# A change to a kernel

A Trainium2 kernel in raw Bass. Each change is traced through the code before it is run; then its result is given, and at the end why.

## The inputs

From the reference program:

~~~python
kernel_name = 'mk_seq_postln_d4_jaxref_r8_10c649'
~~~

The reference program's inputs, by name, type and shape:

~~~text
L0_attn_x: float32 [2, 512, 256]
L0_attn_wq: float32 [256, 256]
L0_attn_wk: float32 [256, 256]
L0_attn_wv: float32 [256, 256]
L0_attn_wu: float32 [256, 256]
L0_attn_wo: float32 [256, 256]
L0_ffn_Wg: float32 [8, 256, 256]
L0_ffn_Wu: float32 [8, 256, 256]
L0_ffn_Wd: float32 [8, 256, 256]
L0_ffn_Ga: float32 [2, 256, 64]
L0_ffn_Gb: float32 [2, 64, 256]
L0_ffn_Ua: float32 [2, 256, 64]
L0_ffn_Ub: float32 [2, 64, 256]
L0_ffn_Da: float32 [2, 256, 64]
L0_ffn_Db: float32 [2, 64, 256]
L0_ffn_Wr: float32 [256, 8]
L0_ffn_temperature: float32 [1]
L1_attn_w_q: float32 [256, 2048]
L1_attn_w_kv: float32 [256, 1024]
L1_attn_w_dense: float32 [2048, 256]
L1_ffn_wg: float32 [32, 256]
L1_ffn_w1: float32 [32, 256, 96]
L1_ffn_v1: float32 [32, 256, 96]
L1_ffn_w2: float32 [32, 96, 256]
L2_attn_W_kvD: float32 [64, 256]
L2_attn_W_qD: float32 [64, 256]
L2_attn_W_kU: float32 [128, 64]
L2_attn_W_vU: float32 [256, 64]
L2_attn_W_qU: float32 [128, 64]
L2_attn_W_rk: float32 [128, 256]
L2_attn_W_rq: float32 [128, 64]
L2_attn_W_o: float32 [256, 256]
L2_ffn_w_up_q: int32 [1024, 256]
L2_ffn_w_up_scale: float32 [1024, 4]
L2_ffn_b_up: float32 [1024]
L2_ffn_w_up_lora_a: float32 [256, 16]
L2_ffn_w_up_lora_b: float32 [16, 1024]
L2_ffn_w_down_q: int32 [256, 1024]
L2_ffn_w_down_scale: float32 [256, 16]
L2_ffn_b_down: float32 [256]
L2_ffn_w_down_lora_a: float32 [1024, 16]
L2_ffn_w_down_lora_b: float32 [16, 256]
L3_attn_Wq: float32 [256, 2048]
L3_attn_Wk: float32 [256, 2048]
L3_attn_Wv: float32 [256, 2048]
L3_attn_Wo: float32 [2048, 256]
L3_attn_lambda_q1: float32 [64]
L3_attn_lambda_k1: float32 [64]
L3_attn_lambda_q2: float32 [64]
L3_attn_lambda_k2: float32 [64]
L3_attn_gn_weight: float32 [2048]
L3_attn_gn_bias: float32 [2048]
L3_ffn_w1: float32 [704, 256]
L3_ffn_w2: float32 [704, 256]
L3_ffn_w3: float32 [256, 704]
~~~

## The kernel

This version passes the check below. Parts that the changes do not touch are left out, as marked.

~~~python
import math
from contextlib import ExitStack
import concourse.bass as bass
from concourse import mybir
P = 128
F32 = mybir.dt.float32
BF16 = mybir.dt.bfloat16
I32 = mybir.dt.int32
F32R = mybir.dt.float32r
ALU = mybir.AluOpType
ACT = mybir.ActivationFunctionType
AX = mybir.AxisListType
D = 256
NT = 8
T = NT * P
DC = D // P
BATCH = 2
SEQ = T // BATCH
HALF = 512
# ... lines 20 to 51 left out
    def sb(self, name, shape, dt=F32):
        return self.stack.enter_context(self.nc.sbuf_tensor(f"{self.name}_{name}", shape, dt))
# ... lines 54 to 70 left out
def finish_layer(nc, env, name, nk, hidden, w, out=None, exact_w=False, whole=True):
    bank, x_tok, x_feat = env.bank, env.x_tok, env.x_feat
    with Stage(nc, name) as st:
        h_hi, h_lo = (st.sb(f"h_{n}", [P, 2, T], F32R) for n in ("hi", "lo"))
# ... lines 75 to 135 left out
        def _(dve):
# ... lines 137 to 160 left out
            if out is None:
                for j in range(4):
                    half, c = j // 2, j % 2
                    cols = slice(half * HALF, (half + 1) * HALF)
                    dve.wait_ge(copied, copies * (j + 1))
                    nc.vector.tensor_tensor(env.x_lo[:, c, cols], x_feat[:, c, cols] if whole else bank[j],
                                            env.x_hi[:, c, cols].bitcast(F32), ALU.subtract)
        @block.scalar
        def _(act):
# ... lines 170 to 182 left out
            if out is None:
                for j in range(4):
                    half, c = j // 2, j % 2
                    cols = slice(half * HALF, (half + 1) * HALF)
                    act.wait_ge(transposed, j + 1)
                    if whole:
                        nc.scalar.activation(x_feat[:, c, cols], bank[j], ACT.Copy).then_inc(copied, 1)
                    nc.scalar.activation(env.x_hi[:, c, cols], bank[j], ACT.Copy).then_inc(copied, 1)
# ... lines 191 to 200 left out
def linear_attention(nc, env):
    bank, x_tok, ident, src = env.bank, env.x_tok, env.ident, env.src
    HEADS, HD = 16, 16
    names = ["L0_attn_wq", "L0_attn_wk", "L0_attn_wv", "L0_attn_wu", "L0_attn_wo"]
    with Stage(nc, "linatt") as st:
# ... lines 206 to 208 left out
        q_feat = st.sb("q_feat", [P, DC, T])
# ... lines 210 to 214 left out
        o_feat = st.sb("o_feat", [P, DC, T])
# ... lines 216 to 219 left out
        with ExitStack() as inner:
# ... lines 221 to 263 left out
            def _(pe):
# ... lines 265 to 292 left out
                x_parts = lambda c, cols: (env.x_hi[:, c, cols], env.x_lo[:, c, cols])
                w_parts = lambda c, cols: (w_hi[:, c, cols], w_lo[:, c, cols])
# ... lines 295 to 375 left out
            def _(dve):
# ... lines 377 to 379 left out
                for job, (hi, lo, c, cols) in enumerate(parts):
                    dve.wait_ge(t_copied_act, job + 1)
                    nc.vector.tensor_tensor(lo[:, c, cols], bank[job % 4], hi[:, c, cols].bitcast(F32), ALU.subtract).then_inc(t_low_made, 1)
# ... lines 383 to 420 left out
class GatedExperts:
# ... lines 422 to 484 left out
    def tensor_program(self, pe, groups, selector, w_bcast, before_first):
        nc, env = self.nc, self.env
        def turn(i, first, last):
            for q in range(2 * self.CH):
# ... lines 489 to 493 left out
                for half in range(2):
                    cols = slice(half * HALF, (half + 1) * HALF)
# ... lines 496 to 499 left out
                    for k, made in ((0, self.gate_made), (1, self.up_made)):
                        for c in range(DC):
                            mm = product3(nc, env.bank[3 * half + k], (self.w_hi[:, cs, k, c], self.w_lo[:, cs, k, c]),
                                          (env.x_hi[:, c, cols], env.x_lo[:, c, cols]), start=c == 0, stop=c == DC - 1)
# ... lines 504 to 511 left out
def golden_experts(nc, env):
    bank, x_feat, ident, src = env.bank, env.x_feat, env.ident, env.src
    E, F, R, NL = 8, 256, 64, 2
# ... lines 515 to 517 left out
    with Stage(nc, "golden") as st:
# ... lines 519 to 521 left out
        before = st.sb("before", [P, E, E])
# ... lines 523 to 529 left out
        w_rows = st.sb("w_rows", [E * 3, T], BF16)
        w_bcast = st.sb("w_bcast", [3, E, T], BF16)
        hidden = st.sb("hidden", [P, E * FC, T])
# ... lines 533 to 543 left out
        with ExitStack() as inner:
# ... lines 545 to 639 left out
            def _(dve):
# ... lines 641 to 665 left out
                other = fallback[:].unsqueeze(2).to_broadcast([P, NT, E, E])
                steps.add(nc.vector.tensor_tensor(pair[:], other, mine, ALU.is_gt))
                steps.do(dve, nc.vector.tensor_tensor(pair_eq[:], other, mine, ALU.is_equal))
# ... lines 669 to 690 left out
def causal_transposes(nc, env, probs, made):
    for b, chunks in CAUSAL_BANKS:
        for kt, at in chunks:
            for qt in range(kt, QT):
                last = nc.tensor.transpose(env.bank[b][:, at + (qt - kt) * P:at + (qt - kt + 1) * P],
                                           probs(qt)[:, kt * P:(kt + 1) * P], env.ident[:])
        last.then_inc(made, 1)
def grouped_attention(nc, env):
    bank, x_feat, src = env.bank, env.x_feat, env.src
# ... lines 700 to 706 left out
    with Stage(nc, "gqa") as st:
# ... lines 708 to 714 left out
        q_feat = st.sb("q_feat", [P, HPG, T])
        k_feat = st.sb("k_feat", [P, T])
# ... lines 717 to 719 left out
        ctx = st.sb("ctx", [P, HEADS, T])
# ... lines 721 to 723 left out
        with ExitStack() as inner:
# ... lines 725 to 731 left out
            zeroed, w_rounded, w_split = sem("zeroed"), sem("w_rounded"), sem("w_split")
# ... lines 733 to 750 left out
            def _(pool):
                nc.gpsimd.memset(zeros[:], 0.0).then_inc(zeroed, 1)
                pool.wait_ge(zeroed, 1)
# ... lines 754 to 765 left out
            def _(pe):
                def project(g, j):
                    kind, h, half = jobs[j]
                    cols = slice(half * HALF, (half + 1) * HALF)
# ... lines 770 to 778 left out
                    else:
                        w_hi, w_lo = (wk_hi, wk_lo) if kind == "k" else (wq_hi, wq_lo)
                        for c in range(DC):
                            last = product3(nc, out, (w_hi[:, c, h * HD:(h + 1) * HD], w_lo[:, c, h * HD:(h + 1) * HD]),
                                            (env.x_hi[:, c, cols], env.x_lo[:, c, cols]), start=c == 0, stop=c == DC - 1)
# ... lines 784 to 822 left out
            def _(act):
                def read_projection(g, j):
                    kind, h, half = jobs[j]
                    cols = slice(half * HALF, (half + 1) * HALF)
                    act.wait_ge(proj_made, g * JOBS + (j + 1))
                    if kind == "q":
                        read = nc.scalar.activation(q_feat[:, h, cols], job_bank(j), ACT.Copy, scale=SCALE)
                    elif kind == "k":
                        read = nc.scalar.activation(k_feat[:, cols], job_bank(j), ACT.Copy)
# ... lines 832 to 891 left out
def top8_experts(nc, env):
    bank, x_feat, ident, src = env.bank, env.x_feat, env.ident, env.src
    E, F = 32, 96
# ... lines 895 to 899 left out
    with Stage(nc, "top8") as st:
        down_w = st.sb("down_w", [P, GROUPS * CH, D])
        hidden = st.sb("hidden", [P, GROUPS * CH, T])
        with Stage(nc, "top8_work") as work:
# ... lines 904 to 908 left out
            w_rows = work.sb("w_rows", [E * 3, T], BF16)
            w_bcast = work.sb("w_bcast", [ROWS, GROUPS, T], BF16)
# ... lines 911 to 1008 left out
def latent_attention(nc, env):
    bank, x_feat, ident, src = env.bank, env.x_feat, env.ident, env.src
# ... lines 1011 to 1023 left out
    with Stage(nc, "mla") as st:
# ... lines 1025 to 1027 left out
        ctx = st.sb("ctx", [P, CHUNKS, T])
        with Stage(nc, "mla_proj") as pr:
# ... lines 1030 to 1036 left out
            latent = pr.sb("latent", [P, T])
# ... lines 1038 to 1044 left out
            zeroed, high_made, split_made, copied = pr.sem("zeroed"), pr.sem("high_made"), pr.sem("split_made"), pr.sem("copied")
# ... lines 1046 to 1132 left out
            def _(pool):
                nc.gpsimd.memset(o_pad[:], 0.0).then_inc(zeroed, 1)
                pool.wait_ge(zeroed, 1)
# ... lines 1136 to 1138 left out
                nc.gpsimd.memset(v_pad[:], 0.0).then_inc(zeroed, 1)
                pool.wait_ge(zeroed, 2)
# ... lines 1141 to 1170 left out
        with Stage(nc, "mla_att") as at:
            qk_pair = at.sb("qk_pair", [P, NT, 2, P])
            v_pair = at.sb("v_pair", [P, 2, NT, PAIR * PAD])
            qk_feat = at.sb("qk_feat", [P, 2, 2, T], F32R)
            probs = at.sb("probs", [P, 2, QT, SEQ])
            probs_t = at.sb("probs_t", [P, QT, SEQ])
            neg_max = at.sb("neg_max", [P, 2, QT])
            row_sum = at.sb("row_sum", [P, 2, QT])
            inv_sum = at.sb("inv_sum", [P, 2, QT])
            qk_staged, feat_made, feat_read = (at.sem(n) for n in ("qk_staged", "feat_made", "feat_read"))
            v_staged = [at.sem("v_staged0"), at.sem("v_staged1")]
            scores_made, maxed, exped = at.sem("scores_made"), at.sem("maxed"), at.sem("exped")
            inverted, probs_ready = at.sem("inverted"), at.sem("probs_ready")
            t_made, t_read_act, t_read_dve = at.sem("t_made"), at.sem("t_read_act"), at.sem("t_read_dve")
            ctx_made, ctx_read = at.sem("ctx_made"), at.sem("ctx_read")
            block = at.stack.enter_context(nc.Block())
# ... lines 1187 to 1343 left out
def four_bit_ffn(nc, env):
    bank, x_tok, ident, src = env.bank, env.x_tok, env.ident, env.src
# ... lines 1346 to 1348 left out
    with Stage(nc, "q4") as st:
        up_hi, up_lo = (st.sb(f"up_{n}", [P, DC, H], F32R) for n in ("hi", "lo"))
        down_t = st.sb("down_t", [P, HC, D])
        hidden = st.sb("hidden", [P, HC, T])
# ... lines 1353 to 1367 left out
        with ExitStack() as inner:
# ... lines 1369 to 1405 left out
            def _(pe):
                pe.wait_ge(small_loaded, 6 * 16)
                for c in range(DC):
                    nc.tensor.transpose(bank[4][0:R, c * P:(c + 1) * P], up_a[:, c, :], ident[:])
                nc.tensor.transpose(bank[4][:, D:D + HC], b_rows[:], ident[0:HC, 0:HC]).then_inc(at_made, 1)
                for c in range(HC):
                    last = nc.tensor.transpose(bank[5 + c // 4][0:R, (c % 4) * P:(c % 4 + 1) * P], down_a[:, c, :], ident[:])
                last.then_inc(at_made, 1)
                pe.wait_ge(at_read, 4)
                pe.wait_ge(dequantised, 1)
                for c in range(DC):
                    for hh in range(2):
                        b = 2 * c + hh
                        nc.tensor.matmul(bank[b][:], up_at[:, c * P:(c + 1) * P], up_b[:, hh * 512:(hh + 1) * 512], start=True, stop=False)
                        for i in range(4):
                            last = nc.tensor.matmul(bank[b][:, i * P:(i + 1) * P], up_nat[:, 4 * hh + i, c * P:(c + 1) * P],
                                                    ident[:], start=False, stop=i == 3)
                        last.then_inc(w_made, 1)
                pe.wait_ge(dequantised, 2)
                for j in range(4):
                    pe.wait_ge(up_split, j + 1)
                    for i in range(2):
                        hc, cols = 2 * j + i, bank[j][:, i * D:(i + 1) * D]
                        nc.tensor.matmul(cols, down_at[:, hc * P:(hc + 1) * P], down_b[:], start=True, stop=False)
                        for c in range(DC):
                            last = nc.tensor.matmul(cols[:, c * P:(c + 1) * P], down_nat[:, c, hc * P:(hc + 1) * P],
                                                    ident[:], start=False, stop=c == DC - 1)
                    last.then_inc(w_made, 1)
                for j in range(2 * HC):
                    hc, half = j // 2, j % 2
                    if j >= 4:
                        pe.wait_ge(hidden_read, j - 3)
                    for c in range(DC):
                        unit, cols = slice(hc * P, (hc + 1) * P), slice(half * HALF, (half + 1) * HALF)
                        last = product3(nc, bank[4 + j % 4][:], (up_hi[:, c, unit], up_lo[:, c, unit]),
                                        (env.x_hi[:, c, cols], env.x_lo[:, c, cols]), start=c == 0, stop=c == 1)
                    last.then_inc(hidden_made, 1)
            @block.scalar
            def _(act):
                act.wait_ge(at_made, 1)
                nc.scalar.activation(up_at[:], bank[4][0:R, 0:D], ACT.Copy).then_inc(at_read, 1)
                nc.scalar.activation(b_up[:], bank[4][:, D:D + HC], ACT.Copy).then_inc(at_read, 1)
                act.wait_ge(at_made, 2)
                for i in range(2):
                    nc.scalar.activation(down_at[:, i * 512:(i + 1) * 512], bank[5 + i][0:R, :], ACT.Copy).then_inc(at_read, 1)
                for j in range(8):
                    act.wait_ge(w_made, j + 1)
                    dst = up_hi[:, j // 2, (j % 2) * 512:(j % 2 + 1) * 512] if j < 4 else \
                        down_t[:, 2 * (j - 4):2 * (j - 4) + 2, :].rearrange("p c d -> p (c d)")
                    nc.scalar.activation(dst, bank[j % 4][:], ACT.Copy).then_inc(w_read, 1)
                act.wait_ge(at_read, 4)
                for j in range(2 * HC):
                    hc, half = j // 2, j % 2
                    act.wait_ge(hidden_made, j + 1)
                    nc.scalar.activation(hidden[:, hc, half * HALF:(half + 1) * HALF], bank[4 + j % 4][:], ACT.Relu,
                                         bias=b_up[:, hc:hc + 1]).then_inc(hidden_read, 1)
        finish_layer(nc, env, "fin5", HC, hidden, down_t, out=env.out if env.last == 6 else None)
def differential_attention(nc, env):
    bank, psum, x_feat, ident, src = env.bank, env.psum, env.x_feat, env.ident, env.src
    HEADS, DH = 16, 64
    HD = 2 * DH
    LAMBDA_INIT = 0.8
    SCALE = 1.0 / math.sqrt(DH)
    PAIRS = HEADS // 2
    TURN = 4
    PROJ = 3
    dram = {n: src[f"L3_attn_W{n}"].rearrange("(c p) e -> p c e", p=P) for n in "qkv"}
    with Stage(nc, "diff") as st:
        gn_rows = st.sb("gn_rows", [HEADS, 2, HD])
        gn = st.sb("gn", [P, 2, HEADS])
        ctx_tok = st.sb("ctx_tok", [P, NT, HEADS, HD])
        stats = st.sb("stats", [P, HEADS, NT, 6])
        gn_loaded = st.sem("gn_loaded")
        with Stage(nc, "diff_att") as at:
            lam_in = at.sb("lam_in", [P, 4, DH])
            lam_prod = at.sb("lam_prod", [P, 2, DH])
            lam_dot = at.sb("lam_dot", [P, 2])
            neg_lam = at.sb("neg_lam", [P, 1])
            w = at.sb("w", [P, 2, 3, DC, HD])
            w_hi, w_lo = (at.sb(f"w_{n}", [P, 2, 2, DC, HD], F32R) for n in ("hi", "lo"))
# ... lines 1486 to 1492 stand in the diff
            mixed_t = at.sb("mixed_t", [P, 2, QT, SEQ])
            neg_max = at.sb("neg_max", [P, QT, 2])
            row_sum = at.sb("row_sum", [P, QT, 2])
            inv_sum = at.sb("inv_sum", [P, TURN, QT, 2])
            ratio = at.sb("ratio", [P, QT])
            sem = at.sem
            lam_loaded, lam_steps, lam_exped = sem("lam_loaded"), sem("lam_steps"), sem("lam_exped")
            w_loaded = [sem("w_loaded0"), sem("w_loaded1")]
            zeroed, w_rounded, w_split = sem("zeroed"), sem("w_rounded"), sem("w_split")
            proj_made, v_read = sem("proj_made"), sem("v_read")
            k_high_made, k_low_made, k_copied = sem("k_high_made"), sem("k_low_made"), sem("k_copied")
            q_high_made, q_low_made = sem("q_high_made"), sem("q_low_made")
            scores_made, maxed, exped = sem("scores_made"), sem("maxed"), sem("exped")
            inverted, ratioed, mixed_made = sem("inverted"), sem("ratioed"), sem("mixed_made")
            t_made, t_read = sem("t_made"), sem("t_read")
            ctx_made, ctx_read, stats_made = sem("ctx_made"), sem("ctx_read"), sem("stats_made")
            block = at.stack.enter_context(nc.Block())
            high = [slice(0, DH), slice(DH, P)]
            other = [slice(DH, P), slice(0, DH)]
            @block.sync
            def _(sp):
                def load(h, slot):
                    for j, n in enumerate("kqv"):
                        sp.dma_start(w[:, slot, j], dram[n][:, :, bass.ts(h, HD)]).then_inc(w_loaded[slot], 16)
                load(0, 0)
                load(1, 1)
                for i, n in enumerate(("q1", "k1", "q2", "k2")):
                    sp.dma_start(lam_in[:, i], src[f"L3_attn_lambda_{n}"].partition_broadcast(P)).then_inc(lam_loaded, 16)
                sp.dma_start(gn_rows[:, 0], src["L3_attn_gn_weight"].rearrange("(h p) -> h p", p=P)).then_inc(gn_loaded, 16)
                sp.dma_start(gn_rows[:, 1], src["L3_attn_gn_bias"].rearrange("(h p) -> h p", p=P)).then_inc(gn_loaded, 16)
                with sp.Fori(0, PAIRS - 1) as i:
                    for slot in range(2):
                        sp.wait_ge(proj_made, i * (4 * PROJ) + (slot + 1) * 2 * PROJ)
                        load(i * 2 + (slot + 2), slot)
                sp.wait_ge(gn_loaded, 32)
            @block.gpsimd
            def _(pool):
                def split(head, slot, loaded):
                    pool.wait_ge(w_loaded[slot], loaded)
                    nc.gpsimd.tensor_tensor(w_hi[:, slot], w[:, slot, 0:2], zeros[:], ALU.add).then_inc(w_rounded, 1)
                    pool.wait_ge(w_rounded, head + 1)
# ... lines 1534 to 1540 stand in the diff
                    for slot in range(2):
                        pool.wait_ge(proj_made, i * (4 * PROJ) + (slot + 1) * 2 * PROJ)
                        split(i * 2 + (slot + 2), slot, i * 48 + 96)
            @block.tensor
            def _(pe):
                def project(unit, u, j):
                    slot, half = (u // 2) % 2, u % 2
                    cols = slice(half * HALF, (half + 1) * HALF)
                    if j == 0 and (not isinstance(unit, int) or unit):
                        pe.wait_ge(q_low_made, unit)
                    elif j == 1:
                        pe.wait_ge(k_low_made, unit + 1)
                    elif j == 2:
                        pe.wait_ge(v_read, unit + 1)
                    if j != 1:
                        for c in range(DC):
                            last = product3(nc, bank[7], (w_hi[:, slot, j // 2, c], w_lo[:, slot, j // 2, c]),
                                            (env.x_hi[:, c, cols], env.x_lo[:, c, cols]), start=c == 0, stop=c == DC - 1)
                    else:
                        for k in range(4):
                            t = 4 * half + k
                            for c in range(DC):
                                last = nc.tensor.matmul(bank[7][:, k * P:(k + 1) * P], x_feat[:, c, t * P:(t + 1) * P],
                                                        w[:, slot, 2, c, :], start=c == 0, stop=c == DC - 1)
                    last.then_inc(proj_made, 1)
                def score_pair(unit, b, qt):
                    n = unit * QT + qt
                    if qt == 0:
                        pe.wait_ge(k_low_made, unit + 1)
                        pe.wait_ge(k_copied, unit + 1)
                        pe.wait_ge(q_low_made, unit + 1)
                    if qt >= 2 or not isinstance(unit, int) or unit:
                        pe.wait_ge(exped, n - 1)
                    queries = slice(b * SEQ + qt * P, b * SEQ + (qt + 1) * P)
                    keys = slice(b * SEQ, (b + 1) * SEQ)
# ... lines 1576 to 1582 stand in the diff
                        pe.wait_ge(t_read, unit * QT + (kt - 1))
                    for qt in range(QT):
                        last = nc.tensor.transpose(bank[4 + kt % 2][:, qt * P:(qt + 1) * P],
                                                   mixed[:, u % 2, qt, kt * P:(kt + 1) * P], ident[:])
                    last.then_inc(t_made, 1)
                def context(unit, u, qts):
                    slot, b = u // 2, u % 2
                    if qts[0] == 0:
                        pe.wait_ge(v_read, unit + 1)
                        pe.wait_ge(t_read, unit * QT + QT)
                        if not isinstance(unit, int) or unit:
                            pe.wait_ge(ctx_read, unit)
                    for qt in qts:
                        for kt in range(QT):
                            last = nc.tensor.matmul(bank[6][:, qt * P:(qt + 1) * P], mixed_t[:, u % 2, kt, qt * P:(qt + 1) * P],
                                                    v_tok[:, slot, b * QT + kt, :], start=kt == 0, stop=kt == QT - 1)
                    if qts[-1] == QT - 1:
                        last.then_inc(ctx_made, 1)
                def turn(i, first, last):
                    for u in range(TURN):
                        unit = i * TURN + u
                        projecting = not (last and u >= 1)
                        pe.wait_ge(mixed_made, unit + 1)
                        transpose_chunk(unit, u, 0)
                        transpose_chunk(unit, u, 1)
                        if not (first and u == 0):
                            context(unit - 1, (u - 1) % TURN, (2, 3))
                        if not (last and u == TURN - 1):
                            score_pair(unit + 1, (u + 1) % 2, 2)
                        transpose_chunk(unit, u, 2)
                        transpose_chunk(unit, u, 3)
                        if not (last and u == TURN - 1):
                            score_pair(unit + 1, (u + 1) % 2, 3)
                        if projecting:
                            if u % 2 == 1:
                                pe.wait_ge(w_split, i * 2 + ((u + 3) // 2 + 1))
                            project(unit + 3, u + 3, 0)
                        if not (last and u >= 2):
                            score_pair(unit + 2, u % 2, 0)
                        context(unit, u, (0, 1))
                        if projecting:
                            if u % 2 == 1:
                                pe.wait_ge(w_loaded[(u + 3) // 2 % 2], i * 48 + 96)
                            project(unit + 3, u + 3, 1)
                        if not (last and u >= 2):
                            score_pair(unit + 2, u % 2, 1)
                        if projecting:
                            project(unit + 3, u + 3, 2)
                pe.wait_ge(w_loaded[0], 48)
                pe.wait_ge(w_split, 1)
# ... lines 1633 to 1638 stand in the diff
                project(2, 2, 0)
                score_pair(1, 1, 0)
                pe.wait_ge(w_loaded[1], 48)
                project(2, 2, 1)
                score_pair(1, 1, 1)
                project(2, 2, 2)
                turn(0, True, False)
                with pe.Fori(1, PAIRS - 1) as i:
                    turn(i, False, False)
                turn(PAIRS - 1, False, True)
                units = PAIRS * TURN
                context(units - 1, TURN - 1, (2, 3))
            @block.scalar
            def _(act):
                def k_high(unit, u):
                    cols = slice(u % 2 * HALF, (u % 2 + 1) * HALF)
                    act.wait_ge(proj_made, unit * PROJ + 1)
                    for m in range(2):
                        last = nc.scalar.activation(k_twice[m][high[m], cols], bank[7][high[m]], ACT.Copy)
                    last.then_inc(k_high_made, 1)
                def k_copy(unit, u):
                    cols = slice(u % 2 * HALF, (u % 2 + 1) * HALF)
                    act.wait_ge(k_high_made, unit + 1)
                    for m in range(2):
                        last = nc.scalar.activation(k_twice[m][other[m], cols], k_twice[m][high[m], cols].bitcast(F32), ACT.Copy)
                    last.then_inc(k_copied, 1)
                def q_high(unit, u):
                    cols = slice(u % 2 * HALF, (u % 2 + 1) * HALF)
                    act.wait_ge(proj_made, unit * PROJ + 3)
                    for m in range(2):
                        last = nc.scalar.activation(q_both[m][high[m], cols], bank[7][high[m]], ACT.Copy, scale=SCALE)
                    last.then_inc(q_high_made, 1)
                def read_v(unit, u):
                    slot, half = (u // 2) % 2, u % 2
                    act.wait_ge(proj_made, unit * PROJ + 2)
                    nc.scalar.activation(v_tok[:, slot, 4 * half:4 * half + 4, :].rearrange("p t e -> p (t e)"), bank[7],
                                         ACT.Copy).then_inc(v_read, 1)
                def exps(unit, qt):
                    n = unit * QT + qt
                    act.wait_ge(maxed, n + 1)
                    if qt == 0 and (not isinstance(unit, int) or unit):
                        act.wait_ge(mixed_made, unit)
                    for m in range(2):
                        last = nc.scalar.activation(probs[:, qt, m, :], bank[2 * (qt % 2) + m], ACT.Exp, bias=neg_max[:, qt, m:m + 1],
                                                    accum_out=row_sum[:, qt, m:m + 1])
                    last.then_inc(exped, 1)
                def copy_transposed(unit, u, kt):
                    act.wait_ge(t_made, unit * QT + (kt + 1))
                    nc.scalar.activation(mixed_t[:, u % 2, kt, :], bank[4 + kt % 2], ACT.Copy).then_inc(t_read, 1)
                def turn(i, first, last):
                    for u in range(TURN):
                        unit = i * TURN + u
                        ahead = not (last and u == TURN - 1)
                        projecting = not (last and u >= 1)
                        if not (last and u >= 2):
                            q_high(unit + 2, u + 2)
                        if ahead:
                            exps(unit + 1, 0)
                        copy_transposed(unit, u, 0)
                        copy_transposed(unit, u, 1)
                        if ahead:
                            exps(unit + 1, 1)
                            exps(unit + 1, 2)
                        copy_transposed(unit, u, 2)
                        copy_transposed(unit, u, 3)
                        if projecting:
                            k_high(unit + 3, u + 3)
                        if ahead:
                            exps(unit + 1, 3)
                        if projecting:
                            k_copy(unit + 3, u + 3)
                            read_v(unit + 3, u + 3)
                act.wait_ge(lam_steps, 2)
                nc.scalar.activation(lam_dot[:], lam_dot[:], ACT.Exp).then_inc(lam_exped, 1)
                for unit in range(2):
                    k_high(unit, unit)
                    k_copy(unit, unit)
                    read_v(unit, unit)
                    q_high(unit, unit)
                for qt in range(QT):
                    exps(0, qt)
                k_high(2, 2)
                k_copy(2, 2)
                read_v(2, 2)
                turn(0, True, False)
                with act.Fori(1, PAIRS - 1) as i:
                    turn(i, False, False)
                turn(PAIRS - 1, False, True)
            @block.vector
            def _(dve):
                def k_lower(unit, u):
# ... lines 1730 to 1736 stand in the diff
                    cols = slice(u % 2 * HALF, (u % 2 + 1) * HALF)
                    dve.wait_ge(q_high_made, unit + 1)
                    for m in range(2):
                        last = nc.vector.scalar_tensor_tensor(q_both[m][other[m], cols], bank[7][high[m]], SCALE,
                                                              q_both[m][high[m], cols].bitcast(F32), ALU.mult, ALU.subtract)
                    last.then_inc(q_low_made, 1)
                def row_max(unit, qt):
                    dve.wait_ge(scores_made, unit * QT + (qt + 1))
                    nc.vector.tensor_reduce(neg_max[:, qt, :], psum[:, 2 * (qt % 2):2 * (qt % 2) + 2, :], AX.X, ALU.max,
                                            negate=True).then_inc(maxed, 1)
                def mix(unit, u):
                    dve.wait_ge(exped, unit * QT + QT)
                    nc.vector.reciprocal(inv_sum[:, u], row_sum[:]).then_inc(inverted, 1)
                    dve.wait_ge(inverted, unit + 1)
                    nc.vector.scalar_tensor_tensor(ratio[:], inv_sum[:, u, :, 1], neg_lam[:], row_sum[:, :, 0], ALU.mult,
                                                   ALU.mult).then_inc(ratioed, 1)
                    dve.wait_ge(ratioed, unit + 1)
                    for qt in range(QT):
                        last = nc.vector.scalar_tensor_tensor(mixed[:, u % 2, qt, :], probs[:, qt, 1, :], ratio[:, qt:qt + 1],
                                                              probs[:, qt, 0, :], ALU.mult, ALU.add)
                    last.then_inc(mixed_made, 1)
                def read_context(unit, u, head):
                    b = u % 2
                    dve.wait_ge(ctx_made, unit + 1)
                    for qt in range(QT):
                        last = nc.vector.tensor_scalar(ctx_tok[:, b * QT + qt, bass.ds(head, 1), :], bank[6][:, qt * P:(qt + 1) * P].unsqueeze(1),
                                                       inv_sum[:, u, qt, 0:1], None, ALU.mult)
                    last.then_inc(ctx_read, 1)
                def context_stats(unit, u, head):
                    b = u % 2
                    dve.wait_ge(ctx_read, unit + 1)
                    for qt in range(QT):
                        last = nc.vector.bn_stats(stats[:, bass.ds(head, 1), b * QT + qt, :], ctx_tok[:, b * QT + qt, bass.ds(head, 1), :])
                    last.then_inc(stats_made, 1)
                def turn(i, first, last):
                    for u in range(TURN):
                        unit = i * TURN + u
                        ahead = not (last and u == TURN - 1)
                        before = not (first and u == 0)
                        head = i * 2 + (u - 1) // 2 if u else i * 2 - 1
                        if ahead:
                            row_max(unit + 1, 0)
                        if not (last and u >= 2):
                            q_lower(unit + 2, u + 2)
                        if ahead:
                            row_max(unit + 1, 1)
                            row_max(unit + 1, 2)
                        if before:
                            read_context(unit - 1, (u - 1) % TURN, head)
                        if ahead:
                            row_max(unit + 1, 3)
                        if before:
                            context_stats(unit - 1, (u - 1) % TURN, head)
                        if not (last and u >= 1):
                            k_lower(unit + 3, u + 3)
                        if ahead:
                            mix(unit + 1, (u + 1) % TURN)
                steps = Steps(lam_steps)
                dve.wait_ge(lam_loaded, 64)
                steps.do(dve, nc.vector.tensor_tensor(lam_prod[:], lam_in[:, 0:4:2, :], lam_in[:, 1:4:2, :], ALU.mult))
                steps.do(dve, nc.vector.tensor_reduce(lam_dot[:], lam_prod[:], AX.X, ALU.add))
                dve.wait_ge(lam_exped, 1)
                steps.do(dve, nc.vector.tensor_tensor(neg_lam[:], lam_dot[:, 1:2], lam_dot[:, 0:1], ALU.subtract))
                steps.do(dve, nc.vector.tensor_scalar(neg_lam[:], neg_lam[:], LAMBDA_INIT, None, ALU.subtract))
                for unit in range(2):
                    k_lower(unit, unit)
                    q_lower(unit, unit)
                for qt in range(QT):
                    row_max(0, qt)
                k_lower(2, 2)
                mix(0, 0)
                turn(0, True, False)
                with dve.Fori(1, PAIRS - 1) as i:
                    turn(i, False, False)
                turn(PAIRS - 1, False, True)
                read_context(PAIRS * TURN - 1, TURN - 1, HEADS - 1)
                context_stats(PAIRS * TURN - 1, TURN - 1, HEADS - 1)
        with Stage(nc, "diff_norm") as no:
            feat = no.sb("feat", [P, HEADS, T])
            wo = no.sb("wo", [P, HEADS, D])
# ... lines 1817 to 1890 left out
def ternary_ffn(nc, env):
    bank, ident, src = env.bank, env.ident, env.src
# ... lines 1893 to 1896 left out
    with Stage(nc, "tern") as st:
# ... lines 1898 to 1902 left out
        hidden = st.sb("hidden", [P, HC, T])
# ... lines 1904 to 2030 left out
def program(nc, src, out, last=8):
    env = Env()
    env.golden = (1.0 / math.e, 0.5 - math.log(4.0 / 3.0), 0.5)
    env.src, env.out, env.last = src, out.rearrange("b s d -> (b s) d"), last
    with ExitStack() as keep:
        sb = lambda n, shape, dt=F32: keep.enter_context(nc.sbuf_tensor(n, shape, dt))
        env.x_tok = sb("x_tok", [P, NT, D])
        env.x_feat = sb("x_feat", [P, DC, T])
        env.x_hi = sb("x_hi", [P, DC, T], F32R)
        env.x_lo = sb("x_lo", [P, DC, T], F32R)
# ... lines 2041 to 2046 left out
        env.bank = [env.psum[:, i, :] for i in range(8)]
# ... lines 2048 to 2084 left out
~~~

## The check

Each version is built for the chip and then run in the instruction-level simulator with its race detector on. The run must end, and the outputs must be finite and agree with the reference within bounds. A version can fail by a data race, a semaphore race, a deadlock, NaN or inf, wrong values, a read of memory that it has not written, or a refusal by the build. The simulator fills memory that was never written with NaN and refuses most reads of bytes that still belong to an earlier tile.

## Change 1, to the kernel above

~~~diff
--- before.py
+++ after.py
@@ -1486,7 +1486,7 @@
             zeros = at.sb("zeros", [P, 2, DC, HD])
             q_both = [at.sb(f"q{m}_both", [P, T], F32R) for m in (1, 2)]
             k_twice = [at.sb(f"k{m}_twice", [P, T], F32R) for m in (1, 2)]
-            k_low = at.sb("k_low", [P, T], F32R)
+            k_low = [at.sb(f"k{m}_low", [P, T], F32R) for m in (1, 2)]
             v_tok = at.sb("v_tok", [P, 2, NT, HD])
             probs = at.sb("probs", [P, QT, 2, SEQ])
             mixed = at.sb("mixed", [P, 2, QT, SEQ])
@@ -1534,7 +1534,10 @@
                     nc.gpsimd.tensor_tensor(w_lo[:, slot], w[:, slot, 0:2], w_hi[:, slot].bitcast(F32),
                                             ALU.subtract).then_inc(w_split, 1)
                 nc.gpsimd.memset(zeros[:], 0.0).then_inc(zeroed, 1)
-                pool.wait_ge(zeroed, 1)
+                for m in range(2):
+                    pool.wait_ge(zeroed, m + 1)
+                    nc.gpsimd.memset(k_low[m][other[m], :].bitcast(F32), 0.0).then_inc(zeroed, 1)
+                pool.wait_ge(zeroed, 3)
                 for slot in range(2):
                     split(slot, slot, 48)
                 with pool.Fori(0, PAIRS - 1) as i:
@@ -1576,7 +1579,7 @@
                     for m in range(2):
                         out = bank[2 * (qt % 2) + m]
                         nc.tensor.matmul(out, q_both[m][:, queries], k_twice[m][:, keys], start=True, stop=False)
-                        last = nc.tensor.matmul(out, q_both[m][high[m], queries], k_low[high[m], keys], start=False, stop=True)
+                        last = nc.tensor.matmul(out, q_both[m][:, queries], k_low[m][:, keys], start=False, stop=True)
                     last.then_inc(scores_made, 1)
                 def transpose_chunk(unit, u, kt):
                     if kt >= 2 or not isinstance(unit, int) or unit:
@@ -1633,6 +1636,7 @@
                 for unit in range(2):
                     for j in range(PROJ):
                         project(unit, unit, j)
+                pe.wait_ge(zeroed, 3)
                 for qt in range(QT):
                     score_pair(0, 0, qt)
                 pe.wait_ge(w_split, 2)
@@ -1730,7 +1734,7 @@
                     cols = slice(u % 2 * HALF, (u % 2 + 1) * HALF)
                     dve.wait_ge(k_high_made, unit + 1)
                     for m in range(2):
-                        last = nc.vector.tensor_tensor(k_low[high[m], cols], bank[7][high[m]], k_twice[m][high[m], cols].bitcast(F32),
+                        last = nc.vector.tensor_tensor(k_low[m][high[m], cols], bank[7][high[m]], k_twice[m][high[m], cols].bitcast(F32),
                                                        ALU.subtract)
                     last.then_inc(k_low_made, 1)
                 def q_lower(unit, u):
~~~

### Trace

1. The hunks in order.
   - Hunk 1: `k_low`, one `[P, T]` F32R tensor, becomes a list of two. That adds 1024 × 4 = 4096 bytes per partition.
   - Hunk 2: on gpsimd, two memsets of `k_low[m][other[m], :].bitcast(F32)`; `zeroed` now climbs to 3.
   - Hunk 3: the second score matmul goes from 64 rows to all 128, reading `q_both[m]` whole and `k_low[m]` whole.
   - Hunk 4: `pe.wait_ge(zeroed, 3)` before the first `score_pair`.
   - Hunk 5: the vector write goes to `k_low[m][high[m], cols]`.

2. Arithmetic. `q_both[m]` holds q_hi on `high[m]` and, by `q_lower`, `SCALE*bank - q_hi` = q_lo on `other[m]`. `k_twice[m]` holds k_hi on both halves. The first matmul gives (q_hi + q_lo)·k_hi. The second formerly gave q_hi·k_low over `high[m]`. Now the `high[m]` rows give the same, and the `other[m]` rows give q_lo·0 = 0 if those rows are zero and q_lo is finite. The sum is unchanged.

3. Are the zero rows covered? `high[0]` = 0:64 and `other[0]` = 64:128; m=1 is reversed. The memsets cover `other[m]` over all T = 1024 columns. `k_lower` writes only `high[m]`, with `cols` of one half, so no later write touches the zeros. Units 0 and 1 fill columns 0:512 and 512:1024; `score_pair(0, 0, qt)` reads keys 0:512, written by `k_lower(0,0)`. Finite everywhere.

4. Is q_lo written before the wider read? The first matmul already reads `q_both[m][:, queries]` whole, after `pe.wait_ge(q_low_made, unit + 1)`. The new operand is that same access, so it brings in no new bytes of q.

5. Do the memsets race with `k_lower`? Their partitions are disjoint from `high[m]`: 64:128 against 0:64 of `k_low[0]`, and the reverse for `k_low[1]`. No shared byte, so no order is needed between gpsimd and vector.

6. Semaphore `zeroed`. The zeros memset takes it to 1; `pool.wait_ge(zeroed, 1)`; memset m=0 takes it to 2; `pool.wait_ge(zeroed, 2)`; memset m=1 takes it to 3; `pool.wait_ge(zeroed, 3)`. Each increment is issued only after the prior value is reached, so each value has one possible source. PE's wait for 3 needs all three. The printed code shows no other increment within this stage; `zeroed` is `at.sem`, created for it.

7. Deadlock? PE waits `w_split` 1 first, which gpsimd reaches after its `zeroed` 3 wait and `split(0, 0, 48)`. gpsimd's memsets wait on nothing from PE. So when PE reaches `zeroed` 3, the value already stands. The wait costs nothing, and also gives PE a direct order on the memsets. Later score pairs follow it on the PE queue.

8. Reuse of `k_low` columns. `k_lower(2, 2)` overwrites columns 0:512 in `high[m]` while score pairs of unit 0 read them. It waits `k_high_made` 3, which follows `proj_made` 7, raised by `project(2, 2, 0)`, issued on PE after all four `score_pair(0, 0, qt)`. The Trainium skill's TensorE page says MATMULs start and complete in program order, so those reads have ended. In a turn, `project(unit + 3, u + 3, 0)` comes after `score_pair(unit + 1, (u + 1) % 2, 3)`, the last read of that parity's half. The chain holds for the split buffers as for the one. Unit 1's half likewise: `project(3, 3, 0)` in turn 0, u=0 follows `score_pair(1, 1, 3)`.

9. Legality. The memset goes through a `bitcast(F32)` view; the value 0.0 has the same bits. The F32R tensor is written by a view of another dtype: would a builder check on rounded F32R producers object? Zeros need no rounding, but the printed code has no other memset into F32R through a bitcast, so the builder's attitude to it is not shown here. Start partitions 64 and 0 with 64 rows are quadrant aligned. The matmul has K=128, M=128, N=512, both operands F32R, the same form as the first matmul, and one bank out. `tensor_tensor` for m=1: `k_twice` and output both start at partition 64, bank input in PSUM at 64; one SBUF input.

10. PSUM accumulation. `start=True, stop=False` then `start=False, stop=True`, both over the same 128 partitions and bank. Formerly the K=64 tile sat at row 0 or 64; now both use the whole array, which removes a row-tile mix.

11. Space. The growth is 4 KiB per partition. The visible `diff_att` tensors: w 12288, w_hi and w_lo 8192 each, zeros 2048, q_both 8192, k_twice 8192, k_low 8192, v_tok 8192, probs 16384, mixed 16384, mixed_t 16384, lam about 3 KiB: near 108 KiB. `diff` adds gn_rows 1024, ctx_tok 65536 and stats 3072, about 68 KiB. `Env` has x_tok, x_feat, x_hi, x_lo at 8192 each, 32 KiB. Total about 208 KiB, at the limit, so bytes are needed.

12. In bytes: w 2·3·2·128·4 = 6144, not 12288; w_hi and w_lo 2·2·2·128·4 = 4096 each; zeros 2·2·128·4 = 2048. q_both, k_twice, k_low 8192 each; v_tok 2·8·128·4 = 8192; probs, mixed, mixed_t with QT = 4, SEQ = 512: 16384 each. lam 1024 + 1024 + 12; small ones about 250. Sum: 16384 + 32768 + 49152 + 2310 = 100614. `diff`: 1024 + 64 + 65536 + 3072 = 69696. `Env` 32768 plus ident 512 or so. Total about 203600 bytes of about 208 KiB, leaving some 9 KiB; lines 2041 to 2046 are unseen.

13. Weighing. Values, order and semaphores close. The riskiest new access is PE's full-row read of `k_low[m][:, keys]`, closed by `pe.wait_ge(zeroed, 3)` and `k_low_made`. What remains is the builder's view of the bitcast memset and unseen space in `Env`. The forecast is a pass.

Verdict before the run: it passes the check (chance of passing: 85 in 100).

### Result

The version passed the check. It also gave the right result on a Trainium2 chip.

## Why change 1 passed

A near version failed with a data race:

~~~text
RaceCondition: Serialization hazard (Pool instruction with Q7 core 4 writing SBUF partitions 64-79 then Pool instruction with Q7 core 0 writing SBUF partitions 64-79): the earlier instruction is Pool instruction #128 and engine Pool is only synchronized with Pool instructions through #127 when the current instruction issues; two Q7 cores both reading, or both writing, the same 16 SBUF partitions at the same time can corrupt data and hang the Pool engine (seen on trn2 hardware). Make the Pool engine wait for the earlier instruction's completion before it issues the current one.
Earlier instruction:
[cut]
~~~

From that version to this one:

~~~diff
--- before.py
+++ after.py
@@ -1536,4 +1536,5 @@
                 nc.gpsimd.memset(zeros[:], 0.0).then_inc(zeroed, 1)
                 for m in range(2):
+                    pool.wait_ge(zeroed, m + 1)
                     nc.gpsimd.memset(k_low[m][other[m], :].bitcast(F32), 0.0).then_inc(zeroed, 1)
                 pool.wait_ge(zeroed, 3)
~~~

The change holds because the new zero rows are written before they are read and because the Pool writes that make them are kept apart. The riskiest place is the pair of new memsets beside `memset(zeros[:], 0.0)`. `zeros` starts at partition 0 and spans 128; `k_low[0][other[0], :]` covers partitions 64 to 127, `k_low[1][other[1], :]` 0 to 63. Pool cores are counted from the operand's start partition, so partitions 64-79 belong to core 4 in the first memset and to core 0 in the second.

The line that keeps this right is `pool.wait_ge(zeroed, m + 1)` inside the loop: each memset is issued only after the one before has completed. The near version lacks just that line, and its message names core 4 then core 0, both writing partitions 64-79. The pair is the `zeros` memset and the m=0 memset, the only Pool write in this block that starts at partition 64. The rule is the message's: two Q7 cores both reading, or both writing, the same 16 partitions need a wait for completion, though the bytes differ. The GPSIMD page supports the ground of it: consecutive Pool instructions are no barrier between cores.

On the reading side, `pe.wait_ge(zeroed, 3)` orders the zeros before the full-row matmul, and `other[m]` times zero adds nothing to q_hi·k_low.

The trace in hindsight. Step 6 came nearest: it traced the waits between memsets, but only to show that each semaphore value has one source. Step 5 compared bytes between gpsimd and vector; no step asked which Q7 core serves which partitions, so the hazard these waits close was not found.

Step 11's "w 12288, w_hi and w_lo 8192 each" is false: 6144 and 4096, as step 12 corrects. Its "lam about 3 KiB" is false too, since `lam_in` and `lam_prod` take 1536 bytes, and its listed figures sum to about 113 KiB, not 108. Step 12's sums add up (100614 + 69696 + 32768 = 203078, plus about 512 for ident), but two of its terms are false: `lam_prod` is 2·64·4 = 512 bytes, not 1024, and `gn` is 2·16·4 = 128, not 64. By these two terms the total is about 450 bytes too high.

Step 9's doubt about the bitcast memset and step 12's about unseen space are settled: the build accepted both. Step 12 guessed ident.

To carry over. When Pool instructions with different start partitions follow one another, both reading or both writing the same 16-partition groups, check for a completion wait or an explicit drain between them, even where their bytes are disjoint.
